# A change to a kernel

A Trainium2 kernel in raw Bass. Each change is traced through the code before it is run; then its result is given, and at the end why.

## The inputs

From the reference program:

~~~python
kernel_name = 'mk_gps_d1_gnn_r8_08c565'
~~~

The reference program's inputs, by name, type and shape:

~~~text
x: float32 [6250, 256]
src: int32 [100000]
dst: int32 [100000]
edge_attr_64: float32 [100000, 64]
node_vec1: float32 [6250, 1]
L0_gnn_W_self: float32 [256, 256]
L0_gnn_W_func: float32 [256, 256]
L0_gnn_W_att: float32 [1, 576]
L0_mix_Wq: float32 [256, 256]
L0_mix_bq: float32 [256]
L0_mix_Wk: float32 [256, 256]
L0_mix_bk: float32 [256]
L0_mix_Wv: float32 [256, 256]
L0_mix_bv: float32 [256]
L0_mix_Wo: float32 [256, 256]
L0_mix_bo: float32 [256]
L0_mix_W1: float32 [256, 1024]
L0_mix_b1: float32 [1024]
L0_mix_W2: float32 [1024, 256]
L0_mix_b2: float32 [256]
L0_mix_ln1_g: float32 [256]
L0_mix_ln1_b: float32 [256]
L0_mix_ln2_g: float32 [256]
L0_mix_ln2_b: float32 [256]
L0_ffn_router_w1: float32 [256, 128]
L0_ffn_router_b1: float32 [128]
L0_ffn_router_w2: float32 [128, 6]
L0_ffn_router_b2: float32 [6]
L0_ffn_expert_w1: float32 [6, 256, 256]
L0_ffn_expert_b1: float32 [6, 256]
L0_ffn_expert_w2: float32 [6, 256, 256]
L0_ffn_expert_b2: float32 [6, 256]
L0_ffn_expert_w3: float32 [6, 256, 256]
L0_ffn_expert_b3: float32 [6, 256]
~~~

## The kernel

This version passes the check below. Parts that the changes do not touch are left out, as marked.

~~~python
from contextlib import ExitStack
import concourse.bass as bass
from concourse import mybir
F32 = mybir.dt.float32
I32 = mybir.dt.int32
U32 = mybir.dt.uint32
BF16 = mybir.dt.bfloat16
F32R = mybir.dt.float32r
ALU = mybir.AluOpType
ACT = mybir.ActivationFunctionType
AX = mybir.AxisListType
N, D = 6250, 256
E, ED = 100000, 64
R = 125
GROUP = 2 * R
GROUPS = N // GROUP
BLOCKS = N // R
# ... lines 18 to 20 left out
QS, CS = 85, 10
# ... lines 22 to 33 left out
ORDER = {by: {w: n + 1 for n, w in enumerate(sorted(((k, what) for k in range(RUNS) for what in at),
                                                    key=lambda w: (RUN * w[0] + at[w[1]], first * w[0], list(at).index(w[1]))))}
# ... lines 36 to 44 left out
APART = 1e3
LEAST = -3e4
CHUNK = 32
SPLIT = 112
ATTRS = 3
# ... lines 50 to 62 stand in the diff
PB = 3
FOUT = [(GROUPS + FB - 1 - k) // FB for k in range(FB)]
TOUT = [(GROUPS + XB - 1 - k) // XB for k in range(XB)]
BIG = 1e30
EPS = 1e-5
# ... lines 68 to 71 left out
PACK = 9
# ... lines 73 to 75 left out
RANKS_IN = (6, 1, 1)
# ... lines 77 to 86 left out
    def did(self, ins):
        ins.then_inc(self.sem, 1)
        self.k += 1
# ... lines 90 to 93 left out
def freed(eng, sem, count):
    if not (isinstance(count, int) and count <= 0):
        eng.wait_ge(sem, count)
# ... lines 97 to 101 left out
def build(nc, x, src, dst, attr, wselfT, wfuncT, wfunc, att_nodes, att_edge, wq, wk, wv, wo, w1, w2,
# ... lines 103 to 105 left out
    with ctx:
        def sb(name, shape, dt=F32, stack=ctx):
            return stack.enter_context(nc.sbuf_tensor(name, shape, dt))
        sems = {}
        def s(name):
            if name not in sems:
                sems[name] = ctx.enter_context(nc.semaphore(name))
            return sems[name]
        xn_rows = nc.dram_tensor("xn_rows", (N, D), F32).ap()
# ... lines 115 to 127 left out
        def rows_of(t, g):
            v = t.rearrange("(g j p) d -> g p j d", j=2, p=R)
            return v[bass.ds(g, 1)].rearrange("g p j d -> (g p) j d")
        ident = sb("ident", [128, 128])
        bmask = sb("bmask", [128, 128])
# ... lines 133 to 166 left out
        spread = acc[0:BLOCKS, after_reset:after_reset + CS * QS // 2].bitcast(BF16)
# ... lines 168 to 175 left out
        p_phi = [acc[:, after_ew + (1 + k) * 2 * D:after_ew + (2 + k) * 2 * D].rearrange("p (j n) -> p j n", j=2)
                 for k in range(PB)]
        assert after_ew + (1 + PB) * 2 * D <= BLOCKS * (D + 1)
# ... lines 179 to 183 left out
        before = sb("before", [TABLES, 1])
        gates = sb("gates", [RUNS, TABLES + 2 + 3, RUN])
        spare = sb("spare", [128, 4 * 258])
        m_x, zrow = spare[0:R, 0:2 * D].rearrange("p (j n) -> p j n", j=2), spare[:, 2 * D:3 * D]
        p_v3 = sb("p_v3", [R, 2, 258])
        m_xr = p_v3[:].rearrange("p j n -> p (j n)")[:, 0:2 * D].rearrange("p (j n) -> p j n", j=2)
        work = sb("work", [128, 16 * 512])
        def w(k, shape, n=1):
            v = work[0:shape[0], 512 * k:512 * (k + n)]
            size = 1
            for a in shape[1:]:
                size *= a
            v = v[:, 0:size]
            if len(shape) == 3:
                v = v.rearrange("p (a b) -> p a b", a=shape[1])
            return v
        xn_in, xnT_in = w(0, [R, 2, D]), w(1, [128, 2, GROUP])
        f_self = w(1, [R, 2, D])
# ... lines 202 to 213 stand in the diff
        blocks_oh = w(14, [QS, CS, BLOCKS])
        m_q, m_e, m_r, m_n = w(2, [128, 2, GROUP]), w(3, [128, 2, GROUP]), w(4, [128, 2, GROUP]), w(5, [128, 2, GROUP])
        m_z, m_y, m_yb, m_yT = w(6, [R, 2, D]), w(7, [R, 2, D]), w(8, [R, 2, D]), w(9, [128, 2, GROUP])
        m_h = w(10, [128, FC, GROUP], 4)
# ... lines 218 to 271 left out
        kvbd = sb("kvbd", [128, 2, 128], stack=place)
        ksbd = sb("ksbd", [128, 2, 128], stack=place)
# ... lines 274 to 295 left out
        bank = [ctx.enter_context(nc.psum_tensor(f"bank{i}", [128, 512], F32)) for i in range(8)]
        def pt(b):
            return bank[b][:, 0:2 * GROUP].rearrange("p (c n) -> p c n", c=2)
        def pr_(b):
            return bank[b][0:R, :].rearrange("p (j n) -> p j n", j=2)
        def ph(b):
            return bank[b][:, :].rearrange("p (c n) -> p c n", c=2)
# ... lines 303 to 318 left out
        def scored(k, what):
# ... lines 320 to 322 left out
        chain = bank[2]
# ... lines 324 to 326 left out
        def _(sp):
            def load(sem, dst_, src_):
                sp.dma_start(dst_, src_).then_inc(s(sem), 16)
            def load_rows(sem, dst_, src_):
                for a, b in ((0, SPLIT), (SPLIT, R)):
                    sp.dma_start(dst_[a:b], src_[a:b]).then_inc(s(sem), 16)
            with nc.allow_non_contiguous_dma(reason="one index of each pair of edge tiles"):
# ... lines 334 to 336 left out
            def x_in(g):
                freed(sp, s("turned"), g - LN + 1)
                freed(sp, s(f"rows_out{g % LN}"), 32 * (g // LN))
                load_rows(f"group_in{g % LN}", n_x[g % LN], rows_of(x, g))
            attr_v = attr.rearrange("(p c k) f -> c p k f", p=R, k=CHUNK)
            def attr_in(c):
                freed(sp, s("attr_used"), c - ATTRS + 1)
                load_rows(f"third_in{c % ATTRS}", attr_s[:, c % ATTRS], attr_v[c])
# ... lines 345 to 352 left out
            load("w_in", wkv_s[:, :, 0:D], cols(wk))
            load("w_in", wkv_s[:, :, D:2 * D], cols(wv))
            x_in(2)
            attr_in(1)
            for g in range(3, LN):
# ... lines 358 to 368 left out
            def mix_weights(k):
                if k < 6:
                    load("w2_in", rv[:, k, :], rowvecs[k:k + 1, :].to_broadcast([R, D]))
                else:
                    to, src_ = ((wq_s[:], cols(wq)), (wo_s[:], cols(wo)), (w1_s[:], cols(w1)), (w2_s[:], cols(w2)),
                                (bv_bc[:], bkv[:, D:2 * D].to_broadcast([128, D])), (bq_c[:], bq), (b1_c[:], b1),
                                (rb2_bc[:], rb2.to_broadcast([R, EXPERTS])), (rb1_c[:], rb1), (eb_c[:, 0], eb1), (eb_c[:, 1], eb2),
                                (wself_s[:], cols(wselfT)), (rw1_s[:], cols(rw1)), (rw2_s[:], rw2))[k - 6]
                    load("w2_in", to, src_)
            def by_run(t):
                return t.rearrange("k (s z) -> s k z", z=RUN)
            for g in range(GROUPS):
                sp.wait_ge(s("normed"), g + 1)
                load_rows(f"rows_out{g % LN}", rows_of(xn_rows, g), n_x[g % LN])
                if g > 1:
                    columns_out(g - 2)
                    if g - 2 + LN < GROUPS:
                        x_in(g - 2 + LN)
# ... lines 387 to 404 left out
            def kv_in(g):
                k = g % LN
                if g < LN:
                    sp.wait_ge(s(f"rows_out{k}"), 32 * GIN[k])
# ... lines 409 to 416 stand in the diff
                    attr_in(c)
                if g < LOADS_MIX:
# ... lines 419 to 424 stand in the diff
            def relative_in(k):
                freed(sp, s("k_pe"), scored(k - 1, "s2"))
                load("rel_in", rel_oh[:, 0:RUN * R], rel_d[RUN * k:RUN * (k + 1)].rearrange("t e -> (t e)")[None, :].to_broadcast([128, RUN * R]))
            def run_in(k):
                h = k % 2
                freed(sp, s("k_dve"), scored(k - 2, "p"))
# ... lines 431 to 435 left out
            sp.wait_ge(s("v_ones"), 2 * PB + FB + 3)
# ... lines 437 to 439 left out
            for k in range(LN):
                sp.wait_ge(s(f"rows_out{k}"), 32 * GIN[k])
            sp.wait_ge(s("kv_done"), 1)
            def mix_in(g):
# ... lines 444 to 447 left out
                load_rows("m_xn", xn_in, rows_of(xn_rows, g))
            def self_out(g):
                sp.wait_ge(s("l_self"), g + 1)
                load_rows("self_out", rows_of(self_rows, g), l_self)
            def mix_out(g):
                sp.wait_ge(s("m_out"), g + 1)
                load_rows("m_stored", rows_of(mix_rows, g), m_o)
            def whole_in(g):
                freed(sp, s("m_out"), g)
                load_rows("m_whole", m_x, rows_of(x, g))
                load_rows("m_whole", m_xr, rows_of(xn_rows, g))
# ... lines 459 to 487 left out
            def group_in(g):
                freed(sp, s("c_t"), g - CBUF + 1)
                freed(sp, s("c_x1"), g - CBUF + 1)
                for to, rows in ((c_self, self_rows), (c_xn, xn_rows), (c_x2, mix_rows)):
                    load_rows(f"group_in{g % CBUF}", to[g % CBUF], rows_of(rows, g))
# ... lines 493 to 523 left out
            def block_out(b):
                sp.wait_ge(s("o_sum"), b + 1)
                load_rows(f"rows_out{4 + b % 2}", out[R * b:R * (b + 1)], o_out[b % 2])
# ... lines 527 to 538 left out
            for k in range(2):
                sp.wait_ge(s(f"rows_out{4 + k}"), 32 * (GIN[4 + k] + BLOCKS // 2))
        @block.gpsimd
        def _(pool):
# ... lines 543 to 553 left out
            pool.affine_select(out=ident[:], in_=ident[:], compare_op=ALU.not_equal, fill=1.0, base=0,
                               pattern=[[-1, 128]], channel_multiplier=1).then_inc(s("consts"), 1)
            bm = bmask[:].rearrange("p (b k) -> p b k", k=HEAD)
# ... lines 557 to 564 left out
            pool.memset(zeros, 0.0).then_inc(s("consts"), 1)
# ... lines 566 to 580 left out
            pool.wait_ge(s("a_done"), 4)
            pool.wait_ge(s("packed"), 1)
            for k in range(FB):
                pool.wait_ge(s(f"f_out{k}"), 32 * FOUT[k])
# ... lines 585 to 617 left out
        def _(pe):
            def mm(o, l, r, first, last_, **kw):
                return pe.matmul(o, l, r, start=first, stop=last_, **kw)
            pe.wait_ge(s("tab_v"), 1)
            pe.wait_ge(s("consts"), 4)
            for c in range(CS):
                for k in range(KEYS):
                    last = mm(bank[1][0:QS, c:c + 1], below[:, k, c::CS], ones_p[0:LISTS // KEYS, 0:1], k == 0, k == KEYS - 1)
            last.then_inc(s("tab_ps"), 1)
            pe.wait_ge(s("w_in"), 16 * LOADS_EARLY)
            for c in range(2):
                for o in range(2):
                    last = mm(bank[0][:, 2 * c:2 * c + 2], wfunc_s[:, o, c * 128:(c + 1) * 128],
# ... lines 631 to 636 left out
            def its_bank(kind, g, j):
                return bank[ROTATION[SLOT[kind, g, j] % len(ROTATION)]]
            def bank_read(kind, g, j):
                n = SLOT[kind, g, j] - len(ROTATION)
                if n >= 0:
                    was, g0, j0 = PRODUCTS[n]
                    pe.wait_ge(s(READ_BY[was]), g0 + 1 if was == "index" else 2 * g0 + j0 + 1)
            def transposes(g):
                pe.wait_ge(s("normed"), g + 1)
                freed(pe, s("columns"), g)
                for c in range(2):
                    for j in range(2):
                        last = pe.transpose(pt(2)[:, c, j * R:(j + 1) * R], n_x[g % LN][:, j, c * 128:(c + 1) * 128],
                                            ident[0:R, 0:R])
                last.then_inc(s("turned"), 1)
            def func(g, j):
                pe.wait_ge(s("columns"), g + 1)
                bank_read("func", g, j)
                for c in range(2):
                    last = mm(its_bank("func", g, j)[0:R, 0:D + 2], n_xT[g % XB][:, c, j * R:(j + 1) * R], wfuncT_s[:, c, :],
                              c == 0, c == 1)
                last.then_inc(s("func"), 1)
            def kv_part(g, j):
                pe.wait_ge(s(f"group_in{g % LN}"), 32 * GIN[g % LN] + 16 * (g // LN + 1))
# ... lines 661 to 676 stand in the diff
                bank_read("index", a, 0)
                for j in range(JH):
                    k = JH * (a % 2) + j
                    last = pe.transpose(its_bank("index", a, 0)[0:R, j * QS:(j + 1) * QS], (src_f, rel_l)[a // 2][:, k * R:(k + 1) * R],
# ... lines 681 to 687 stand in the diff
                if 0 <= i - 1 < GROUPS:
                    func(i - 1, 0)
                    func(i - 1, 1)
                if 8 <= i < 12:
                    index_columns(i - 8)
                if i == 0:
                    pe.wait_ge(s("tab_v"), 5)
                    for c in range(CS):
                        last = pe.transpose(its_bank("blocks", 0, c // JH)[0:BLOCKS, c % JH * QS:(c % JH + 1) * QS], blocks_oh[:, c, :],
                                            ident[0:QS, 0:QS])
                    last.then_inc(s("tab_ps"), 1)
            for i in range(GROUPS + 2):
                if i < GROUPS:
                    kv_part(i, 0)
                    kv_part(i, 1)
                if i == 1:
                    pe.wait_ge(s("scored"), 2 * GROUPS)
                    pe.transpose(bank[2][0:BLOCKS, 0:R], sc[:], ident[0:R, 0:R]).then_inc(s("look_ps"), 1)
# ... lines 706 to 713 stand in the diff
                for h in range(2):
# ... lines 715 to 721 stand in the diff
                pe.wait_ge(s("m_xnT"), 16 * (g + 1))
                freed(pe, s("l_self"), g)
                for o in range(2):
                    for c in range(2):
                        last = mm(pt(0)[:, o, :], wq_s[:, c, o * 128:(o + 1) * 128], xnT_in[:, c, :], c == 0, c == 1)
                last.then_inc(s("m_q"), 1)
            def self_part(g):
                pe.wait_ge(s("m_qread"), 2 * (g + 1))
                pe.wait_ge(s("m_min"), 2 * (g + 1))
                for j in range(2):
                    for c in range(2):
                        last = mm(pr_(0)[:, j, :], xnT_in[:, c, j * R:(j + 1) * R], wself_s[:, c, :], c == 0, c == 1)
                last.then_inc(s("l_self_ps"), 1)
            def attention(g):
                pe.wait_ge(s("m_phi"), g + 1)
                freed(pe, s("m_yT"), g)
                for o in range(2):
                    last = mm(pt(1)[:, o, :], ksbd[:, o, :], m_n[:, o, :], True, True)
                last.then_inc(s("m_nd"), 1)
            def project(g):
                pe.wait_ge(s("m_att"), g + 1)
                for j in range(2):
                    for c in range(2):
                        last = mm(pr_(1)[:, j, :], m_e[:, c, j * R:(j + 1) * R], wo_s[:, c, :], c == 0, c == 1)
                last.then_inc(s("m_o_ps"), 1)
            def turn(g):
                pe.wait_ge(s("m_y"), g + 1)
                for c in range(2):
                    for j in range(2):
                        last = pe.transpose(pt(1)[:, c, j * R:(j + 1) * R], m_y[:, j, c * 128:(c + 1) * 128],
                                            ident[0:R, 0:R])
                last.then_inc(s("m_T"), 1)
            def hidden(g, f):
                pe.wait_ge(s("m_yT"), g + 1)
                freed(pe, s("m_hread"), g * 8 + f - 1)
                for c in range(2):
                    last = mm(bank[5 + f % 2][:, 0:GROUP], w1_s[:, c, f * 128:(f + 1) * 128], m_yT[:, c, :], c == 0, c == 1)
                last.then_inc(s("m_h"), 1)
            def down(g, j, h):
# ... lines 761 to 764 left out
                for f in range(h * FC // 2, (h + 1) * FC // 2):
                    last = mm(pr_(7)[:, j, :], m_h[:, f, j * R:(j + 1) * R], w2_s[:, f, :], f == 0, f == FC - 1)
                if h == 1:
                    last.then_inc(s("m_d"), 1)
            def look_up(k):
                pe.wait_ge(s("k_dve"), scored(k, "oh"))
                for z in range(RUN):
                    q, c = divmod(RUN * k + z, CS)
                    last = mm(k_look[:, PART * z:PART * (z + 1)], rel_oh[0:R, z * R:z * R + 128], s2_p[:, c * QS + q, :], True, True)
                last.then_inc(s("k_pe"), 1)
            def turn_scores(k):
                pe.wait_ge(s("k_dve"), scored(k, "u1"))
                pe.transpose(k_turn, k_u[:], ident[0:R, 0:R]).then_inc(s("k_pe"), 1)
            def ends(k):
                pe.wait_ge(s("k_dve"), scored(k, "sb"))
                mm(k_ends[:, 0:RUN], k_b[:, 0:1], ident[0:RUN, 0:RUN], True, True)
                mm(k_ends[:, RUN:2 * RUN], k_b[:, R - 1:R], ident[0:RUN, 0:RUN], True, True).then_inc(s("k_pe"), 1)
            def carried(k):
                pe.wait_ge(s("k_dve"), scored(k, "row"))
                mm(k_col, k_rows[0:1, 0, :], ones_row[:, 0:1], True, True)
                mm(k_moved, ones_row[:, 0:R], k_rows[0:1, 2, :], True, True).then_inc(s("k_pe"), 1)
            def turn_back(k):
                pe.wait_ge(s("k_dve"), scored(k, "p"))
                pe.transpose(k_far, k_e[:], ident[0:RUN, 0:RUN]).then_inc(s("k_pe"), 1)
# ... lines 789 to 793 left out
            def step(n):
# ... lines 795 to 797 left out
                mm(bank[3 + n % 2][0:R, 0:D + 1], onehot[:, n % AHEAD, :], ring[:, n % RING, 0:D + 1], True, True).then_inc(s("stepped"), 1)
# ... lines 799 to 804 left out
            def body(i, more=True):
# ... lines 806 to 831 left out
                if i + 1 < GROUPS:
                    down(i + 1, 1, 1)
                steps(i, 22, 30)
                if more:
# ... lines 836 to 853 stand in the diff
            for n in range(-LEAD, -ZS):
                scores(n)
            for i in range(-1, GROUPS):
                body(i, i < GROUPS - 2)
            def residual(g):
# ... lines 859 to 861 left out
                to = pr_(2 + 2 * (g % 2))
                mm(to, ident[0:R, 0:R], c_xn[k], True, False)
                pe.wait_ge(s("c_have"), 2 * g + 2)
                mm(to, ident[0:R, 0:R], c_self[k], False, True).then_inc(s("c_gnn"), 1)
            def norm_turn(g):
                pe.wait_ge(s("normed"), GROUPS + 2 * (g + 1))
                freed(pe, s("c_xT"), g)
                for c in range(2):
                    for j in range(2):
                        last = pe.transpose(pt(1)[:, c, j * R:(j + 1) * R],
                                            accv[:, 2 * g + j, c * 128:(c + 1) * 128], ident[0:R, 0:R])
                last.then_inc(s("c_T1"), 1)
            def router(g):
                pe.wait_ge(s("c_xT"), g + 1)
                freed(pe, s("c_lg"), g - 1)
                for c in range(2):
                    last = mm(bank[3 + 4 * (g % 2)][:, 0:GROUP], rw1_s[:, c, :], c_xT[g % 2][:, c, :], c == 0, c == 1)
                last.then_inc(s("c_rh_ps"), 1)
            def logits(g):
                pe.wait_ge(s("c_rh"), g + 1)
                for j in range(2):
                    last = mm(bank[3 + 4 * (g % 2)][0:R, 256 + 8 * j:256 + 8 * j + EXPERTS],
                              c_rh[g % 2][:, j * R:(j + 1) * R], rw2_s[:], True, True)
                last.then_inc(s("c_lg_ps"), 1)
            def ranks(p):
# ... lines 887 to 889 left out
                to = bank[RANKS_IN[p]]
                mm(to[0:R, 280:280 + n], tri, r_m[:, 0:n], True, False)
                mm(to[0:R, 280:280 + n], ones, r_cum[:, 0:n], False, True)
                mm(to[0:R, 272:272 + EXPERTS], ones, r_e[:, 0, :], True, True).then_inc(s("r_ps"), 1)
# ... lines 894 to 915 left out
            def tile_turn(k):
                pe.wait_ge(s(f"third_in{k % 3}"), 16 * (2 * AIN[k % 3] + k // 3 + 1))
                freed(pe, s("g_xT"), k)
                for c in range(2):
                    for j in range(JT):
                        last = pe.transpose(ph(0)[:, c, j * 128:(j + 1) * 128], g_x[k % 3][:, j, c * 128:(c + 1) * 128],
                                            ident[:])
                last.then_inc(s("g_T"), 1)
            def layer1(k):
# ... lines 925 to 927 left out
                for o in range(2):
                    for c in range(2):
                        last = mm(ph(2 + k % 2)[:, o, 0:T], g_w1[k % 2][:, c, o * 128:(o + 1) * 128],
                                  g_xT[k % 2][:, c, 0:T], c == 0, c == 1)
                last.then_inc(s("g_h1"), 1)
            def layer2(k):
# ... lines 934 to 936 left out
                for o in range(2):
                    for c in range(2):
                        last = mm(ph(4 + k % 2)[:, o, 0:T], g_w2[k % 2][:, c, o * 128:(o + 1) * 128],
                                  g_h1[k % 2][:, c, 0:T], c == 0, c == 1)
                last.then_inc(s("g_h2"), 1)
            def layer3(k):
# ... lines 943 to 945 left out
                for j in range(JT):
                    for c in range(2):
                        last = mm(ph(6 + k % 2)[:, j, :], g_h2[k % 2][:, c, j * 128:(j + 1) * 128],
# ... lines 949 to 967 left out
        def _(act):
# ... lines 969 to 981 left out
            def n_columns(g):
# ... lines 983 to 985 left out
                act.activation(n_xT[g % XB], pt(2), ACT.Copy).then_inc(s("columns"), 1)
            def func_copy(g, j):
                act.wait_ge(s("func"), 2 * g + j + 1)
                if j == 0:
                    freed(act, s(f"f_out{g % FB}"), 32 * (g // FB))
                of = bank[ROTATION[SLOT["func", g, j] % len(ROTATION)]]
                act.activation(f_s[g % FB][:, j, 0:D], of[0:R, 0:D], ACT.Copy).then_inc(s("f_done"), 1)
                act.activation(f_s[g % FB][:, j, D + 1:D + 2], of[0:R, D:D + 1], ACT.Copy).then_inc(s("f_done"), 1)
                act.activation(sc[:, 2 * g + j:2 * g + j + 1], of[0:R, D + 1:D + 2], ACT.Copy).then_inc(s("scored"), 1)
            def func_out(g):
                act.wait_ge(s("f_done"), 4 * g + 4)
                for a, b in ((0, SPLIT), (SPLIT, R)):
                    act.dma_start(rows_of(func_rows, g)[a:b], f_s[g % FB][a:b]).then_inc(s(f"f_out{g % FB}"), 16)
            def kv_parts(g, j):
                act.wait_ge(s("p1_kv"), 2 * g + j + 1)
# ... lines 1001 to 1009 stand in the diff
            for i in range(GROUPS + 3):
                if i < GROUPS:
                    n_rstd(i)
                if 0 <= i - 2 < GROUPS:
# ... lines 1014 to 1018 left out
                if i == 1:
                    act.wait_ge(s("tab_ps"), 3)
                    for h in range(2):
                        act.activation(spread[:, h * JH * QS:(h + 1) * JH * QS],
                                       bank[ROTATION[SLOT["blocks", 0, h]]][0:BLOCKS, 0:JH * QS], ACT.Copy).then_inc(s("spread"), 1)
# ... lines 1024 to 1032 stand in the diff
            def m_queries(g):
                act.wait_ge(s("m_min"), 2 * (g + 1))
                freed(act, s("m_o_ps"), g)
                act.activation(m_e, m_q, ACT.Exp).then_inc(s("m_exp"), 1)
                freed(act, s("m_phi"), g)
# ... lines 1038 to 1041 left out
            def m_turn(g):
                act.wait_ge(s("m_T"), g + 1)
                freed(act, s("m_h"), g * 8)
                act.activation(m_yT, pt(1), ACT.Copy).then_inc(s("m_yT"), 1)
            def m_hidden(g, f):
                act.wait_ge(s("m_h"), g * 8 + f + 1)
                freed(act, s("m_d"), 2 * g)
                act.activation(m_h[:, f], bank[5 + f % 2][:, 0:GROUP], ACT.Relu, bias=b1_c[:, f:f + 1]).then_inc(s("m_hread"), 1)
# ... lines 1050 to 1055 left out
            def shares(n):
                k, z = divmod(n, RUN)
                if z == 0:
                    act.wait_ge(s("k_dve"), scored(k, "ap"))
# ... lines 1060 to 1062 left out
            def rescale(k):
                act.wait_ge(s("k_dve"), scored(k, "cm"))
# ... lines 1065 to 1100 left out
            def self_copy(i):
                act.wait_ge(s("l_self_ps"), i + 1)
                freed(act, s("self_out"), 32 * i)
                act.activation(l_self, pr_(0), ACT.Copy).then_inc(s("l_self"), 1)
# ... lines 1105 to 1107 left out
            def clear(a, b):
                return act.activation(acc[:, a:b], zeros[0:R, 0:1].to_broadcast([R, b - a]), ACT.Copy).then_inc(s("cleared"), 1)
            m_norm(0)
            act.wait_ge(s("kv_done"), 1)
# ... lines 1112 to 1122 left out
            def have_self(g):
# ... lines 1124 to 1126 left out
                for j in range(2):
                    act.activation(c_self[k][:, j], c_self[k][:, j], ACT.Copy,
# ... lines 1129 to 1135 left out
            def norm_copy(g):
                act.wait_ge(s("c_T1"), g + 1)
                freed(act, s("c_rh_ps"), g - 1)
                act.activation(c_xT[g % 2], pt(1), ACT.Copy).then_inc(s("c_xT"), 1)
# ... lines 1140 to 1166 left out
            def turned(k):
                act.wait_ge(s("g_T"), k + 1)
                freed(act, s("g_h1"), k - 1)
                act.activation(g_xT[k % 2][:, :, 0:T], ph(0)[:, :, 0:T], ACT.Copy).then_inc(s("g_xT"), 1)
# ... lines 1171 to 1209 left out
        def _(v):
            t = Own(v, s("tab_own"), 0, 0)
            def p1_statistics(g):
                own = Own(v, s("p1a_own"), 2, g)
                v.wait_ge(s(f"group_in{g % LN}"), 32 * (g // LN + 1))
# ... lines 1215 to 1252 left out
            t.did(v.tensor_scalar(tabs[:, 4, :], tabs[:, 2, :], float(R), None, ALU.mult))
# ... lines 1254 to 1257 left out
            v.tensor_copy(wfuncT_s[:, :, D:D + 2], bank[0][:, 0:4].rearrange("p (c k) -> p c k", c=2)).then_inc(s("tab_v"), 1)
# ... lines 1259 to 1267 left out
            t.did(v.tensor_scalar(bk_p[:, PART, :], bk_p[:, 0, :], ident[0:PART, 0:1], None, ALU.mult))
            t.settle()
            t.did(v.scalar_tensor_tensor(bk_p[:, PART, :], bk_p[:, 1, :], ident[0:PART, 1:2], bk_p[:, PART, :], ALU.mult, ALU.add))
            t.settle()
            v.scalar_tensor_tensor(bk_p[:, PART, :], bk_p[:, 2, :], ident[0:PART, 2:3], bk_p[:, PART, :], ALU.mult,
# ... lines 1273 to 1279 left out
            def p1_edges(c):
                h = c % ATTRS
                v.wait_ge(s(f"third_in{h}"), 32 * (c // ATTRS + 1))
                v.tensor_tensor(attr_s[:, h], attr_s[:, h], awe[:, None, :].to_broadcast([R, CHUNK, ED]),
                                ALU.mult).then_inc(s("attr_mul"), 1)
# ... lines 1285 to 1287 left out
            def kv_phi(g):
                for j in range(2):
                    v.wait_ge(s("p1_exp"), 4 * g + 2 * j + 2)
                    freed(v, s("p1_sum"), 2 * (g - PB) + j + 1)
                    v.scalar_tensor_tensor(p_phi[g % PB][:, j], p_exp[:, j], 1.0, bank[ROTATION[SLOT["kv", g, j] % len(ROTATION)]][0:R, 0:D], ALU.min,
                                           ALU.add).then_inc(s("p1_phi"), 1)
# ... lines 1294 to 1306 left out
            def index_columns(a):
                v.wait_ge(s("a_ps"), a + 1)
                to = (a_src, a_rel)[a // 2]
                j0 = JH * (a % 2)
                v.tensor_copy(to[:, :, j0:j0 + JH].rearrange("p q j -> p j q"),
                              bank[ROTATION[SLOT["index", a, 0] % len(ROTATION)]][0:R, 0:JH * QS].rearrange("p (j q) -> p j q", q=QS)).then_inc(s("a_done"), 1)
            def segment_starts():
# ... lines 1314 to 1316 left out
                t.did(v.tensor_scalar(reset[:, 1:LROW], reset[:, 1:LROW], -BIG, None, ALU.mult))
# ... lines 1318 to 1325 left out
            def carry_gates():
# ... lines 1327 to 1332 left out
                t.did(v.tensor_tensor(carry, carry, run_on, ALU.mult))
                t.did(v.tensor_tensor(first, first, end, ALU.is_equal))
                t.settle()
                t.did(v.tensor_tensor(first, first, carry, ALU.mult))
                t.did(v.scalar_tensor_tensor(where, rel, 1.0, carry, ALU.add, ALU.mult))
                t.settle()
                v.tensor_scalar(where, where, -1.0, None, ALU.add).then_inc(s("gates"), 1)
                v.tensor_scalar(carry, carry, BIG, -BIG, ALU.mult, ALU.add).then_inc(s("gates"), 1)
                v.tensor_scalar(run_on, first, BIG, -BIG, ALU.mult, ALU.add).then_inc(s("gates"), 1)
            def pack_blocks():
# ... lines 1343 to 1347 left out
                to = blk_s.rearrange("p (g z) -> p g z", z=PACK)
                t.did(v.scalar_tensor_tensor(to, each[:, :, PACK:2 * PACK], 64.0, each[:, :, 0:PACK], ALU.mult, ALU.add))
                t.settle()
                t.did(v.scalar_tensor_tensor(to, each[:, :, 2 * PACK:3 * PACK], 4096.0, to, ALU.mult, ALU.add))
                t.settle()
                n = ZS - 3 * PACK
                t.did(v.scalar_tensor_tensor(to[:, :, 0:n], each[:, :, 3 * PACK:ZS], 262144.0, to[:, :, 0:n], ALU.mult, ALU.add))
                t.settle()
                t.did(v.tensor_copy(blk_pk[:], blk_s))
                t.settle()
                v.sem_inc(s("packed"), 1)
            for q in range(EPACK):
# ... lines 1360 to 1366 stand in the diff
            for h in range(2):
                v.memset(rowt[:, h, 0, R:R + 1], 0.0).then_inc(s("v_ones"), 1)
            for g in range(GROUPS):
                if g + 1 < GROUPS:
# ... lines 1371 to 1395 left out
            for g in range(GROUPS):
# ... lines 1397 to 1399 left out
                if g == 2:
                    v.wait_ge(s("look_ps"), 1)
                    t.did(v.tensor_copy(s2_c[:, 0, :], bank[2][0:BLOCKS, 0:R]))
                    t.settle()
                    parts(lambda k: s2_c[:, k, :], lambda k: s2_b[:, k, 0:R], "s2_parts")
            for k in range(LN):
                v.wait_ge(s(f"rows_out{k}"), 32 * GIN[k])
            v.wait_ge(s("kv_done"), 1)
# ... lines 1408 to 1420 stand in the diff
                v.tensor_tensor(wself_s[:, c, c * 128:(c + 1) * 128], wself_s[:, c, c * 128:(c + 1) * 128], ident[:],
                                ALU.subtract).then_inc(s("wself"), 1)
            def blocks_of(i):
                _, values = nc.values_load_multi_w_load_instructions(
# ... lines 1425 to 1434 left out
            def scaled(own, z, mv_, rstd_, j):
                own.did(v.tensor_scalar(z[:, j], z[:, j], mv_[:, j, 0:1], rstd_[:, j:j + 1], ALU.subtract, ALU.mult))
            def by_row(z, to, k, op):
                return v.tensor_tensor(to, z, rv[:, k:k + 1, :].to_broadcast([R, 2, D]), op)
# ... lines 1439 to 1458 left out
            def m_quotient(own, g):
# ... lines 1460 to 1462 left out
                v.tensor_tensor(m_e, m_n, m_q, ALU.mult).then_inc(s("m_att"), 1)
# ... lines 1464 to 1482 left out
            def m_gained(own):
                own.settle()
                own.did(by_row(m_z, m_z, 1, ALU.mult))
# ... lines 1486 to 1513 left out
            def m_gained2(own):
                own.settle()
                own.did(by_row(m_z2, m_z2, 4, ALU.mult))
# ... lines 1517 to 1525 left out
                own.settle()
                own.end()
                v.tensor_tensor(m_o, m_o, m_x, ALU.add).then_inc(s("m_out"), 1)
            def second_half(g):
# ... lines 1530 to 1540 stand in the diff
            m_residual(0)
            m_affine(0)
            m_keep(0)
            v.memset(zrow, 0.0).then_inc(s("zrow"), 1)
            def one_hot(k):
                v.wait_ge(s("rel_in"), 16 * (k + 1))
                v.tensor_scalar(rel_oh[:], rel_oh[:], iota_p[:], None, ALU.is_equal).then_inc(s("k_dve"), 1)
            def of_target(k):
                v.wait_ge(s("k_pe"), scored(k, "s2"))
                v.tensor_reduce(k_u[:], k_look[0:R].rearrange("p (z k) -> p z k", k=PART), AX.X, ALU.add).then_inc(s("k_dve"), 1)
            def of_source(k):
                v.wait_ge(s("k_dve"), scored(k, "u0"))
                v.wait_ge(s(f"rows_in{k % 3}"), 16 * RUN * (k // 3 + 1))
                v.tensor_tensor(k_u[:], k_u[:], ring[:, RUN * (k % 3):RUN * (k % 3 + 1), D + 1], ALU.add).then_inc(s("k_dve"), 1)
            def of_edge(k):
                v.wait_ge(s("k_pe"), scored(k, "ut"))
                v.wait_ge(s(f"run_in{k % 2}"), 64 * (k // 2 + 1))
                v.tensor_tensor(k_e[:], k_turn, rowt[:, k % 2, 1, 0:R], ALU.add).then_inc(s("k_dve"), 1)
            def leaky(k):
                v.wait_ge(s("k_dve"), scored(k, "t"))
                v.scalar_tensor_tensor(k_e[:], k_e[:], 0.01, k_e[:], ALU.mult, ALU.max).then_inc(s("k_dve"), 1)
            def forward(k):
                v.wait_ge(s("k_dve"), scored(k, "le"))
                v.tensor_tensor_scan(k_f[:], rowt[:, k % 2, 0, 0:R], k_e[:], -BIG, ALU.add, ALU.max).then_inc(s("k_dve"), 1)
            def backward(k):
                v.wait_ge(s("k_dve"), scored(k, "sf"))
                v.tensor_tensor_scan(k_b[:, ::-1], rowt[:, k % 2, 0, R:0:-1], k_f[:, ::-1], -BIG, ALU.add, ALU.max).then_inc(s("k_dve"), 1)
            def running(k):
                v.wait_ge(s("k_pe"), scored(k, "fl"))
# ... lines 1570 to 1576 left out
            def carries(k):
                v.wait_ge(s("k_dve"), scored(k, "run"))
# ... lines 1579 to 1581 left out
                v.wait_ge(s("k_dve"), scored(k, "max"))
                v.tensor_tensor(k_rows[:, 2, :], k_rows[:, 1, :], was, ALU.subtract).then_inc(s("k_dve"), 1)
            def moved(k):
                v.wait_ge(s("k_pe"), scored(k, "col"))
                v.tensor_copy(k_mi[:], k_col).then_inc(s("k_dve"), 1)
                freed(v, s("k_corr"), k)
                v.scalar_tensor_tensor(k_cm[:], frel[:, k % 2, :], iota_p[0:R], k_moved, ALU.is_equal, ALU.mult).then_inc(s("k_dve"), 1)
            def whole_max(k):
                v.wait_ge(s("k_dve"), scored(k, "mi"))
                v.tensor_tensor_scan(k_f[:], rowt[:, k % 2, 0, 0:R], k_b[:], k_mi[:], ALU.add, ALU.max).then_inc(s("k_dve"), 1)
            def below_max(k):
                v.wait_ge(s("k_dve"), scored(k, "f2"))
                v.tensor_tensor(k_e[:], k_e[:], k_f[:], ALU.subtract).then_inc(s("k_dve"), 1)
            def kept(k):
                v.wait_ge(s("k_pe"), scored(k, "pt"))
# ... lines 1597 to 1624 left out
            def steps(i, at, z0, z1):
                for z in range(z0, z1):
# ... lines 1627 to 1637 left out
                    to = accv[:, bass.ds(at[z], 1), :].rearrange("p b n -> p (b n)")
                    v.scalar_tensor_tensor(to, to, corr[:, k % 2, y:y + 1], bank[3 + n % 2][0:R, 0:D + 1], ALU.mult,
# ... lines 1640 to 1739 left out
            def rows(g):
# ... lines 1741 to 1744 left out
                for j in range(2):
                    v.scalar_tensor_tensor(c_x1[k][:, j], accv[:, 2 * g + j, 0:D], rden[:, 2 * g + j:2 * g + j + 1],
                                           pr_(2 + 2 * k)[:, j], ALU.mult, ALU.add).then_inc(s("c_r"), 1)
# ... lines 1748 to 1757 left out
            def norm(g):
                k = g % 2
                v.wait_ge(s("rstd"), 2 * GROUPS + g + 1)
                for j in range(2):
                    b = 2 * g + j
                    v.tensor_scalar(accv[:, b, 0:D], c_x1[k][:, j], mv_b[:, b, 0:1], rstd_b[:, b:b + 1], ALU.subtract,
                                    ALU.mult).then_inc(s("normed"), 1)
# ... lines 1765 to 1982 left out
~~~

## The check

Each version is built for the chip and then run in the instruction-level simulator with its race detector on. The run must end, and the outputs must be finite and agree with the reference within bounds. A version can fail by a data race, a semaphore race, a deadlock, NaN or inf, wrong values, a read of memory that it has not written, or a refusal by the build. The simulator fills memory that was never written with NaN and refuses most reads of bytes that still belong to an earlier tile. The race detector takes semaphore waits and drains, with what follows from them, as order. Queue order serves between TensorE's matmuls and transposes, except in the row-tile case below; on another engine it does not order a compute instruction's write after an earlier compute instruction's read, whatever the distance. It also counts as data races, when nothing orders them, two engines on one PSUM bank and 32-partition quadrant, reads included; two matmuls from different row tiles of one tiling mode into one bank and quadrant; and two Pool instructions in which different Q7 cores both read or both write the same 16 partitions, the cores being counted from each operand's start partition. A wait on an engine's compute instruction covers its earlier compute instructions. Most reads of SBUF or PSUM bytes last written under another tensor's name are refused, padding included.

## Change 1, to the kernel above

~~~diff
--- before.py
+++ after.py
@@ -50,13 +50,13 @@
 AIN = [(GROUPS + ATTRS - 1 - k) // ATTRS for k in range(ATTRS)]
 LN = 6
 CBUF = 4
-ROTATION = (0, 1, 3, 4, 5, 6)
+ROTATION = (0, 1, 3, 4, 5)
 PRODUCTS = [("blocks", 0, 0), ("blocks", 0, 1)] + [(kind, g, j) for i in range(1, GROUPS + 1) for kind, g, j in
             [("func", i - 1, 0), ("func", i - 1, 1)] + ([("index", i - 8, 0)] if 8 <= i < 12 else [])] + [
             ("kv", g, j) for g in range(GROUPS) for j in range(2)] + [("spread", k, h) for k in range(PART) for h in range(2)]
 EARLY_ATTR = 8
 SLOT = {p: n for n, p in enumerate(PRODUCTS)}
-READ_BY = {"func": "scored", "kv": "p1_phi", "index": "a_done", "blocks": "spread"}
+READ_BY = {"func": "scored", "kv": "p1_phi", "index": "a_done", "blocks": "spread", "spread": "s2_spread"}
 GIN = [(GROUPS + LN - 1 - k) // LN for k in range(LN)]
 XB = 4
 FB = 3
@@ -202,12 +202,12 @@
         n_x = [w(4 + k, [R, 2, D]) for k in range(LN)]
         n_xT = [w(k, [128, 2, GROUP]) for k in (2, 3, 0, 1)]
         n_again = [w(4 + k, [128, 2, GROUP]) for k in range(LN)]
+        sum_s, sum_t = w(8, [128, 2, D]), w(9, [128, 2, D])
         wkv_s, zeros = w(12, [128, 2, 2 * D], 2), w(15, [128, 260])
         eps_c = sb("eps_c", [R, 1])
         bv_bc = sb("bv_bc", [128, D])
         ones_p = sb("ones_p", [128, 128], BF16)
-        p_v = [[spare[0:R, (2 * k + j) * 258:(2 * k + j + 1) * 258].rearrange("p (c n) -> p c n", c=2) for j in range(2)]
-               for k in range(2)] + [[p_v3[:, j, :].rearrange("p (c n) -> p c n", c=2) for j in range(2)]]
+        p_x = [spare[0:R, 516 * k:516 * (k + 1)].rearrange("p (j n) -> p j n", j=2) for k in range(2)] + [p_v3[:]]
         l_self = sb("l_self", [R, 2, D])[:]
         iota_n = w(0, [LISTS // KEYS, STEPS], 2)
         below = acc[0:LISTS // KEYS, 5000:5000 + KEYS * STEPS // 2].bitcast(BF16).rearrange("p (k n) -> p k n", k=KEYS)
@@ -409,8 +409,16 @@
                 sp.wait_ge(s(f"tiles_out{g % XB}"), 16 * (g // XB + 1))
                 freed(sp, s("p1_kv"), 2 * (g - LN + 1))
                 load(f"group_in{k}", n_again[k].rearrange("p c n -> p (c n)"), xnT_d[g])
+            def rows_again(g):
+                sp.wait_ge(s(f"rows_out{g % LN}"), 32 * (g // LN + 1))
+                if g < PB:
+                    sp.wait_ge(s(f"f_out{g}"), 32 * FOUT[g])
+                freed(sp, s("p1_sum"), 2 * (g - PB + 1))
+                load_rows(f"f_out{g % PB}", p_x[g % PB][:, :, 0:D], rows_of(xn_rows, g))
             for g in range(LN - 1):
                 kv_in(g)
+                if g < PB:
+                    rows_again(g)
             for g in range(GROUPS):
                 c = g + EARLY_ATTR + ATTRS - 1
                 if c < GROUPS:
@@ -419,6 +427,8 @@
                     mix_weights(g)
                 if g + LN - 1 < GROUPS:
                     kv_in(g + LN - 1)
+                if g + PB < GROUPS:
+                    rows_again(g + PB)
                 if g == GROUPS - EARLY_ATTR + 1:
                     sp.wait_ge(s("attr_used"), GROUPS)
                     load("ew_out", ew_d.rearrange("t e -> (t e)").rearrange("(p k) -> p k", p=R), ew_n)
@@ -661,16 +671,16 @@
                 bank_read("kv", g, j)
                 to = its_bank("kv", g, j)
                 for c in range(2):
-                    mm(to[0:R, :], n_again[g % LN][:, c, j * R:(j + 1) * R], wkv_s[:, c, :], c == 0, False,
+                    mm(to[0:R, 0:D], n_again[g % LN][:, c, j * R:(j + 1) * R], wkv_s[:, c, 0:D], c == 0, False,
                        skip_group_check=True)
                 last = mm(to[0:R, 0:D], ones_p[0:PART, 0:R], bk_p[:, PART, :], False, True, skip_group_check=True)
                 last.then_inc(s("p1_kv"), 1)
             def kv_sum(g, j):
                 pe.wait_ge(s("p1_phi"), 2 * g + j + 1)
-                pe.wait_ge(s("p1_v"), 2 * g + j + 1)
+                pe.wait_ge(s(f"f_out{g % PB}"), 32 * FOUT[g % PB] + 32 * (g // PB + 1))
                 for c in range(2):
-                    last = mm(bank[7][:, c * 129:(c + 1) * 129], p_phi[g % PB][:, j, c * 128:(c + 1) * 128],
-                              p_v[g % PB][j][:, c, :], False, False, skip_group_check=True)
+                    last = mm(bank[7 - c][:, 0:D + 1], p_phi[g % PB][:, j, c * 128:(c + 1) * 128],
+                              p_x[g % PB][:, j, 0:D + 1], False, False, skip_group_check=True)
                 last.then_inc(s("p1_sum"), 1)
             def index_columns(a):
                 pe.wait_ge(s("l_done"), a // 2 + 1)
@@ -681,7 +691,8 @@
                                         ident[0:QS, 0:QS])
                 last.then_inc(s("a_ps"), 1)
             pe.wait_ge(s("v_ones"), 2 * PB + FB + 3)
-            mm(bank[7][:, 0:258], zeros[:, 0:128], zeros[:, 0:258], True, False, skip_group_check=True)
+            for c in range(2):
+                mm(bank[7 - c][:, 0:D + 1], zeros[:, 0:128], zeros[:, 0:D + 1], True, False, skip_group_check=True)
             for i in range(GROUPS + 1):
                 if i < GROUPS:
                     transposes(i)
@@ -706,8 +717,9 @@
                 if i >= 2:
                     kv_sum(i - 2, 0)
                     kv_sum(i - 2, 1)
-            mm(bank[7][:, 0:258], zeros[:, 0:128], zeros[:, 0:258], False, True,
-               skip_group_check=True).then_inc(s("kv_done"), 1)
+            for c in range(2):
+                last = mm(bank[7 - c][:, 0:D + 1], zeros[:, 0:128], zeros[:, 0:D + 1], False, True, skip_group_check=True)
+            last.then_inc(s("kv_done"), 1)
             pe.wait_ge(s("spread"), 2)
             pe.wait_ge(s("s2_parts"), PART)
             for k in range(PART):
@@ -715,7 +727,7 @@
                     bank_read("spread", k, h)
                     last = mm(its_bank("spread", k, h)[0:R, 0:JH * QS], s2_b[:, k, 0:R], spread[:, h * JH * QS:(h + 1) * JH * QS],
                               True, True)
-            last.then_inc(s("look_ps"), 1)
+                    last.then_inc(s("look_ps"), 1)
             pe.wait_ge(s("a_done"), 4)
             pe.wait_ge(s("s2_spread"), 2 * PART)
             def queries(g):
@@ -836,18 +848,29 @@
                     turn(i + 2)
                 steps(i, 30, ZS)
             pe.wait_ge(s("w2_in"), 16 * LOADS_MIX)
+            pe.wait_ge(s("kvbd"), 2)
+            for d in range(2):
+                for c in range(2):
+                    last = pe.transpose(bank[3][:, d * D + c * 128:d * D + (c + 1) * 128], sum_s[:, c, d * 128:(d + 1) * 128], ident[:])
+            last.then_inc(s("kv_done"), 1)
             queries(0)
-            pe.wait_ge(s("kvbd"), 4)
+            pe.wait_ge(s("kvbd"), 3)
+            for c in range(2):
+                for d in range(2):
+                    last = mm(bank[4][:, c * 128:(c + 1) * 128], sum_t[:, d, c * 128:(c + 1) * 128],
+                              wkv_s[:, d, D + c * 128:D + (c + 1) * 128], d == 0, d == 1)
+            last.then_inc(s("kv_done"), 1)
+            pe.wait_ge(s("kvbd"), 7)
             for c in range(2):
                 last = pe.transpose(bank[7][:, c * 128:(c + 1) * 128], kvbd[:, c, :], ident[:])
             last.then_inc(s("kv_done"), 1)
             attention(0)
-            pe.wait_ge(s("kvbd"), 5)
+            pe.wait_ge(s("kvbd"), 8)
             for c in range(2):
                 last = mm(bank[7][:, c * D:(c + 1) * D], kvbd[:, c, :], wo_s[:, c, :], True, True)
             last.then_inc(s("kv_done"), 1)
             pe.wait_ge(s("wself"), 2)
-            pe.wait_ge(s("kvbd"), 6)
+            pe.wait_ge(s("kvbd"), 9)
             project(0)
             self_part(0)
             turn(0)
@@ -1001,9 +1024,6 @@
                 kv = bank[ROTATION[SLOT["kv", g, j] % len(ROTATION)]][0:R, :]
                 freed(act, s("p1_phi"), 2 * (g - 1) + j + 1)
                 act.activation(p_exp[:, j], kv[:, 0:D], ACT.Exp).then_inc(s("p1_exp"), 1)
-                freed(act, s("p1_sum"), 2 * (g - PB) + j + 1)
-                act.activation(p_v[g % PB][j][:, :, 0:128], kv[:, D:2 * D].rearrange("p (c n) -> p c n", c=2),
-                               ACT.Copy).then_inc(s("p1_v"), 1)
                 act.wait_ge(s("p1_exp"), 4 * g + 2 * j + 1)
                 act.activation(kv[:, 0:D], kv[:, 0:D], ACT.Relu).then_inc(s("p1_exp"), 1)
             act.wait_ge(s("v_ones"), 2 * PB + FB + 3)
@@ -1024,9 +1044,9 @@
             for g in range(GROUPS):
                 for j in range(2):
                     kv_parts(g, j)
-            act.wait_ge(s("look_ps"), 2)
             for k in range(PART):
                 for h in range(2):
+                    act.wait_ge(s("look_ps"), 2 * k + h + 2)
                     act.activation(s2_p[:, h * JH * QS:(h + 1) * JH * QS, k],
                                    bank[ROTATION[SLOT["spread", k, h] % len(ROTATION)]][0:R, 0:JH * QS],
                                    ACT.Copy).then_inc(s("s2_spread"), 1)
@@ -1360,7 +1380,7 @@
                 t.did(v.memset(powers[:, q, :], float(8 ** q)))
             for k in range(PB):
                 for j in range(2):
-                    v.memset(p_v[k][j][:, :, 128:129], 1.0).then_inc(s("v_ones"), 1)
+                    v.memset(p_x[k][:, j, D:D + 1], 1.0).then_inc(s("v_ones"), 1)
             for k in range(FB):
                 v.memset(f_s[k][:, :, D:D + 1], 1.0).then_inc(s("v_ones"), 1)
             v.memset(rel_oh[:, RUN * R:], 0.0).then_inc(s("v_ones"), 1)
@@ -1408,13 +1428,17 @@
             v.wait_ge(s("w2_in"), 16 * LOADS_MIX)
             v.wait_ge(s("consts"), CONSTS)
             for c in range(2):
-                t.did(v.scalar_tensor_tensor(kvbd[:, c, :], bv_bc[:, c * 128:(c + 1) * 128],
-                                             bank[7][:, c * 129 + 128:c * 129 + 129],
-                                             bank[7][:, c * 129:c * 129 + 128], ALU.mult, ALU.add))
+                v.tensor_copy(sum_s[:, c, :], bank[7 - c][:, 0:D]).then_inc(s("kvbd"), 1)
+            v.wait_ge(s("kv_done"), 2)
+            v.tensor_copy(sum_t.rearrange("p d n -> p (d n)"), bank[3][:, :]).then_inc(s("kvbd"), 1)
+            v.wait_ge(s("kv_done"), 3)
+            for c in range(2):
+                t.did(v.scalar_tensor_tensor(kvbd[:, c, :], bv_bc[:, c * 128:(c + 1) * 128], bank[7 - c][:, D:D + 1],
+                                             bank[4][:, c * 128:(c + 1) * 128], ALU.mult, ALU.add))
             t.settle()
             for c in range(2):
                 v.tensor_tensor(kvbd[:, c, :], kvbd[:, c, :], bmask[:], ALU.mult).then_inc(s("kvbd"), 1)
-                v.tensor_scalar(ksbd[:, c, :], bmask[:], bank[7][:, c * 129 + 128:c * 129 + 129], None,
+                v.tensor_scalar(ksbd[:, c, :], bmask[:], bank[7 - c][:, D:D + 1], None,
                                 ALU.mult).then_inc(s("kvbd"), 1)
             v.wait_ge(s("w2_in"), 16 * LOADS_MIX)
             for c in range(2):
@@ -1530,11 +1554,11 @@
                 own = Own(v, s("mc_own"), 6, g)
                 own.k = 2
                 return own
-            v.wait_ge(s("kv_done"), 2)
+            v.wait_ge(s("kv_done"), 4)
             v.tensor_copy(kvbd[:], bank[7][:, 0:2 * 128].rearrange("p (c n) -> p c n", c=2)).then_inc(s("kvbd"), 1)
             m_clip(0)
             m_sum(0)
-            v.wait_ge(s("kv_done"), 3)
+            v.wait_ge(s("kv_done"), 5)
             v.tensor_copy(wo_s[:], bank[7][:, :].rearrange("p (c n) -> p c n", c=2)).then_inc(s("kvbd"), 1)
             m_attention(0)
             m_biased(0)
~~~

### Trace

1. Hunks in diff order.
- `ROTATION` loses bank 6, and `READ_BY` gains "spread".
- `sum_s`, `sum_t` are added in work slots 8 and 9. `p_v` becomes `p_x`, three [R,2,258] buffers in `spare` and `p_v3`.
- SP gains `rows_again`, which loads xn_rows on `f_out{k}`.
- `kv_part` keeps only the K half. `kv_sum` writes banks 7 and 6, 257 columns each.
- The opening and closing zero matmuls cover both banks.
- `look_ps` is incremented per spread matmul.
- The PE tail gains transposes into bank 3 and products into bank 4, and its `kvbd` waits are renumbered.
- ACT drops the V copy and waits `look_ps` per product.
- DVE fills the ones column and rebuilds `kvbd`; its `kv_done` waits are renumbered.

2. Rotation of five. GROUPS=25, and PART is taken as 3 from the `ident[0:PART, 2:3]` lines. Slots are blocks 0-1, func/index 2-55, kv 56-105, spread 106-111. Func(0,0) takes bank 3, func(0,1) bank 4, func(1,0) bank 5, and func(1,1) slot 5 takes bank 0 after `spread >= 1`. Does PE hang there? It sits in PE trip 2 behind `transposes(2)`, while ACT makes `spread` in its trip i==1, needing `tab_ps` 3 from PE trip 0. There is no cycle.

3. Middle trips. For g of 2 to 7 and 13 to 24, func(g,1) now waits for func(g-2,0), through `scored`. The ACT calls are partly left out, but normed(i+1), awaited by `transposes(i)`, follows n_rstd(i), which ACT issues after its whole trip i-1. Index products sit in slots 18, 21, 24, 27, and their waiters become slots 23, 26, 29, 32. Index 2 is issued in trip 10 and awaited in trip 12. That is a lag of two trips, and DVE's copy waits only `a_ps`, whose producer is earlier on PE. The DVE call site is left out; nothing printed makes a cycle.

4. kv trips. kv(0,0) slot 56 waits on product 51, a func. kv(2,1) slot 61 waits on product 56, with `p1_phi >= 1`. DVE's phi follows `p1_exp` 4g+2j+2, so ACT's Exp and Relu on that bank are finished before the reader signals. Last, kv(24,1) slot 105 waits on kv(22,0), with p1_phi 45. kv_phi(g) needs p1_sum of g-3, already issued on PE.

5. Spread. spread(0,0) slot 106 uses bank 1 and waits on kv(22,1), p1_phi 46. spread(2,1) slot 111 uses bank 1 again and waits on product 106 through `READ_BY["spread"]`: s2_spread >= 1. Would ACT reach that copy, or is it waiting for the whole batch? `look_ps` is 1 from the score transpose, then 2 after spread(0,0). ACT waits 2k+h+2 = 2 first and 7 last, and the total is 1+6=7. The per-product increment breaks what would have been a cycle.

6. `rows_again` as to deadlock. SP issues kv_in(0), then waits `f_out0 >= 32*9`, the stores of func_out(0..24 step 3). Those need PE, DVE and ACT to finish the first pass. SP has already issued every x load and row store there, and attribute chunks 0 to 9 by the `EARLY_ATTR + ATTRS - 1` start. Early edges number eight, so nothing in the first pass needs chunk 10. Then at g=0 SP issues chunk 10 and kv_in(5), and waits p1_sum 2 for rows_again(3). kv_sum(0) runs in PE trip 2, with kv loads 0-4 issued. At g=11, p1_sum 24 needs PE trip 13, whose load was issued at g=8. At g=21, rows_again(24) needs p1_sum 44. It ends.

7. `f_out` shared by two issuers: can an older wait be met by the wrong increment? The first load on each slot is behind `sp.wait_ge(s(f"f_out{g}"), 32 * FOUT[g])`, with FOUT=(9,8,8), so all ACT stores have completed. Pool's 32*FOUT wait is already reached when loads start. PE's wait is 32*FOUT + 32*(g//PB+1), and the next load in the slot waits both sums of the previous group. One pair at a time is in flight, so the full count means landed data.

8. DRAM order. `rows_out{g % LN} >= 32*(g//LN+1)` precedes each reload. Stores on that semaphore are serialized by x_in's wait, so the count identifies the store. Kinds agree: n_x is both the stored row and the source of the transposed copy.

9. Buffers `p_x`. `spare` is 1032 wide; two buffers of 516 fill it. Loads write columns 0-255 and DVE's memset writes column 256. `p_x[..., 0:D + 1]` reads exactly 257, never column 257. v_ones still counts six here. Later m_x, m_xr and zrow writes come after kv_done, which is behind every PE sum and therefore the DMAs awaited there.

10. Accumulators. The opening zero matmuls have start True for columns 0-256 in banks 7 and 6, after `v_ones`; nothing printed in the first two passes now puts a product into bank 6. One accumulation lives in each bank, so no flag clearing hits a neighbour. `zeros` is 260 wide, so 257 fits. The closing `last` on PE covers both, since PE matmuls complete in order.

11. Algebra. Bank 7-c holds phi_c^T xn, 128x256, plus the phi sum in column 256. sum_s[c] copies it. The transpose of sum_s[:,c,d-block] goes to bank 3 at d*256+c*128, which is sum_t[:,d,c-block]. Bank 4 c-block sums over d sum_t^T times wkv_s[:, d, D+c*128:...], giving phi_c^T xn Wv_c. Adding bv times the phi sum gives the biased V result; only diagonal blocks are used because of `bmask`. The c groups in bank 4 are sequential, so the second start does not disturb the finished data.

12. Counts. kvbd: 2 after sum_s, 3 after sum_t, 7 after four masks, 8 and 9 after the two copies; PE waits 2,3,7,8,9. kv_done: 1 closing, 2 transposes, 3 products, 4 and 5 bank 7; DVE waits 1,2,3,4,5. queries(0), bank 0, sits between; its `m_xnT` wait holds the products behind it on PE, but SP's load for it needs `kv_done` 1 and none of the later counts.

13. Banks in the tail. Banks 3 and 4 are free: PE waited `s2_spread >= 2*PART`. DVE reads bank 3 before kvbd 3, and banks 4, 6, 7 before kvbd 7. PE overwrites bank 7 after 7, and hidden and step come after 9. The scalar_tensor_tensor has one PSUM tensor input and a PSUM pointer scalar, which the Trainium skill's PSUM page permits.

14. Work slots. sum_s and sum_t lie over n_x and n_again 4 and 5. DVE waits all rows_out and kv_done first. m_yb (slot 8) and m_yT (slot 9) are written later, after kv_done 4 or m_T. wkv_s in slots 12-13 must survive until kv_done 3; m_h overlays it, but its first write waits `m_h`, a PE increment after those products. Views in left-out lines cannot be checked. The printed load of `mix_in` goes to slot 0.

15. Weighing. No fault was found. The riskiest access is the DMA into `p_x` on the reused `f_out` semaphores, closed by the 32*FOUT wait and PE's offset wait. Next is wkv_s outliving kv_done, closed by the order of PE's tail before hidden. The residual risk is in left-out lines; a pass is expected.

Verdict before the run: it passes the check (chance of passing: 85 in 100).

### Result

The version passed the check. It also gave the right result on a Trainium2 chip.

## Why change 1 passed

A near version deadlocked:

~~~text
DeadlockException: Deadlock detected!
simulate(): machine quiescent with 25 timeline(s) still parked — deadlock:
  core 0 I-19004: parked on SemWait { wait: SyncWait { sync_type: semaphore, id: 191, ant_name: Some("look_ps"), wait_mode: sem_ge_imm, wait_value: Some(2), wait_reg: None }, receive_overhead_ns: 8 }
  core 0 I-2501: parked on SemWait { wait: SyncWait { sync_type: semaphore, id: 166, ant_name: Some("stepped"), wait_mode: sem_ge_imm, wait_value: Some(1), wait_reg: None }, receive_overhead_ns: 8 }
[cut]
~~~

From that version to this one:

~~~diff
--- before.py
+++ after.py
@@ -728,5 +728,5 @@
                     last = mm(its_bank("spread", k, h)[0:R, 0:JH * QS], s2_b[:, k, 0:R], spread[:, h * JH * QS:(h + 1) * JH * QS],
                               True, True)
-            last.then_inc(s("look_ps"), 1)
+                    last.then_inc(s("look_ps"), 1)
             pe.wait_ge(s("a_done"), 4)
             pe.wait_ge(s("s2_spread"), 2 * PART)
@@ -1045,7 +1045,7 @@
                 for j in range(2):
                     kv_parts(g, j)
-            act.wait_ge(s("look_ps"), 2)
             for k in range(PART):
                 for h in range(2):
+                    act.wait_ge(s("look_ps"), 2 * k + h + 2)
                     act.activation(s2_p[:, h * JH * QS:(h + 1) * JH * QS, k],
                                    bank[ROTATION[SLOT["spread", k, h] % len(ROTATION)]][0:R, 0:JH * QS],
~~~

The easiest place to break was the spread products at the end of the kv pass. With `ROTATION` of five banks and six spread products (slots 106 to 111, PART taken as 3), spread(2,1) returns to bank 1, used by spread(0,0). `bank_read` therefore makes PE wait for `s2_spread` >= 1, which ACT gives only after copying the first product.

In this version each matmul carries `last.then_inc(s("look_ps"), 1)`, and ACT waits `2 * k + h + 2`: 2 for the first copy, 7 for the last. The supply is 1 from the score transpose plus 6. So the first copy runs once its own product exists, and PE can go on.

In the near version the increment came after the loop and ACT waited for 2 once, before any copy. PE then needed a copy before issuing the sixth product, while ACT needed the sixth product before any copy. The message shows the parked wait on `look_ps` with value 2. PE's opposite wait on `s2_spread` is in the cut part, so it is likely, not shown. The park on `stepped` >= 1 is likely only a consequence.

The deciding rule comes from the code: where a bank is reused inside a batch and PE waits for its reader, that reader must be released before the reusing product, not by one increment after the batch.

The trace in hindsight. The forecast was right. Step 5 decided it: bank 1 reused at slot 111, `s2_spread` >= 1, ACT's waits 2 to 7 against a total of 7, and the remark that the per-product increment breaks a cycle, which the near run confirms. Step 15 ranks the `f_out` reuse as riskiest, while the near run's failure lay in step 5's place. Steps 2 and 5 took PART as 3 from printed slices; steps 3, 6 and 14 leaned on left-out call sites, early-chunk handling and views. The pass settles those doubts for this version in the simulator, and the chip run gave the right result.

To carry over. When a bank rotation is shortened, compare its length with each batch of products: if the batch is longer and waits for its own readers, check that the readers are released per product and not by one increment after the batch.
